# A change to a kernel

A Trainium2 kernel in raw Bass. Each change is traced through the code before it is run; then its result is given, and at the end why.

## The inputs

From the reference program:

~~~python
kernel_name = 'mk_hybrid_d1_jaxref_r8_9e6b59'
~~~

The reference program's inputs, by name, type and shape:

~~~text
L0_attn_a_x: float32 [8, 256, 256]
L0_attn_a_w_qkv: float32 [256, 768]
L0_attn_a_w_out: float32 [256, 256]
L0_attn_a_q_gain: float32 [16]
L0_attn_b_key: float32 [2, 256, 256]
L0_attn_b_value: float32 [2, 256, 256]
L0_attn_b_Wqkv: float32 [768, 256]
L0_attn_b_Wproj: float32 [256, 256]
L0_attn_b_bproj: float32 [256]
L0_ffn_router_w: float32 [256, 64]
L0_ffn_router_bias: float32 [64]
L0_ffn_wg: float32 [64, 256, 64]
L0_ffn_wu: float32 [64, 256, 64]
L0_ffn_wd: float32 [64, 64, 256]
L0_ffn_swg: float32 [2, 256, 256]
L0_ffn_swu: float32 [2, 256, 256]
L0_ffn_swd: float32 [2, 256, 256]
~~~

## The kernel

This version passes the check below. Parts that the changes do not touch are left out, as marked.

~~~python
from contextlib import ExitStack
import numpy as np
import concourse.bass as bass
from concourse import mybir
F32 = mybir.dt.float32
BF16 = mybir.dt.bfloat16
I32 = mybir.dt.int32
U32 = mybir.dt.uint32
ALU = mybir.AluOpType
ACT = mybir.ActivationFunctionType
AX = mybir.AxisListType
P = 128
B, S, D = 8, 256, 256
NT = B * S // P
TB = S // P
KC = D // P
H, HD = 16, 16
VW = 32
E, FF, K = 64, 64, 4
SH = 512
SC = SH // P
TERMS = [(0, 0), (0, 1), (1, 0), (1, 1), (0, 2), (2, 0)]
KR = len(TERMS) * HD
KM = KR + 24
NTILE = B * S * K // P + E
SLOTS = NTILE * P
EPS_LN, EPS_UNIT = 1e-5, 1e-6
GRING, ERING = 2 * TB * K, 8
class Signal:
    def __init__(self, sem, per_run):
        self.sem, self.per_run = sem, per_run
    def __call__(self, run, count):
        value = count + run * self.per_run
        return self.sem, (max(value, 0) if isinstance(value, int) else value)
def pipeline(eng, items, depth, unroll, step):
    first = 2 * depth
    loops = (items - first) // unroll
    flags = lambda s: [0 <= s - d < items for d in range(depth + 1)]
    for s in range(first):
        step(s, s % unroll, flags(s))
    with eng.Fori(0, loops) as i:
        for j in range(unroll):
            step(i * unroll + (first + j), (first + j) % unroll, [True] * (depth + 1))
    for s in range(first + loops * unroll, items + depth):
        step(s, s % unroll, flags(s))
def build(nc, t):
    with ExitStack() as ctx:
        def sb(name, shape, dt=F32):
            return ctx.enter_context(nc.sbuf_tensor(name, shape, dt))
        def signal(name, per_run=0):
            return Signal(ctx.enter_context(nc.semaphore(name)), per_run)
        X = sb("X", [P, NT, D])
        stats = sb("stats", [P, NT, 6])
        mv = sb("mv", [P, NT, 2])
        ve = sb("ve", [P, NT])
        rstd = sb("rstd", [P, NT])
        bstats = sb("bstats", [P, TB, 6])
        bmv = sb("bmv", [P, TB, 2])
        bve = sb("bve", [P, TB])
        brstd = sb("brstd", [P, TB])
        mhalf = sb("mhalf", [P, NT])
        xn = sb("xn", [P, TB, D])
        xt = sb("xt", [P, KC, S])
        ident = sb("ident", [P, P])
        cb = sb("cb", [P, 5 * P], BF16)
        identb, mask_s, mask_t, ltri, onesb = (cb[:, i * P:(i + 1) * P] for i in range(5))
        hot = sb("hot", [P, H])
        mparts = sb("mparts", [P, 2, TB, 24], BF16)
        negmax = sb("negmax", [P, 2, S], BF16)
        rotm = sb("rotm", [P, P])
        headsum = sb("headsum", [P, 32])
        headsel = sb("headsel", [P, 2 * KC, P])
        cs = sb("cs", [P, 2, S])
        gain = sb("gain", [P, KC])
        wqk = [sb(f"wqk{r}", [P, KC, 2 * D]) for r in range(2)]
        wv = [sb(f"wv{r}", [P, KC, D]) for r in range(2)]
        wo = [sb(f"wo{r}", [P, KC, D]) for r in range(2)]
        bproj = sb("bproj", [P, D])
        rw = sb("rw", [P, KC, E])
        rb = sb("rb", [P, E])
        iot = sb("iot", [P, E])
        jcol = sb("jcol", [P, 1])
        swg = sb("swg", [P, KC, SH])
        swu = sb("swu", [P, KC, SH])
        swd = sb("swd", [P, SC, D])
        oh = sb("oh", [P, NT, K, E], BF16)
        rank = sb("rank", [P, NT, E])
        comb = sb("comb", [P, NT, K])
        slot = sb("slot", [P, NT, K], I32)
        te = sb("te", [1, P], I32)
        big = sb("big", [P, 2 * NT * D])
        v_all = big[:, 0:NT * D].rearrange("p (i h d) -> p i h d", i=NT, h=H)
        xn_all = big[:, 0:NT * D].rearrange("p (i d) -> p i d", i=NT)
        xnt_all = big[:, NT * D:].rearrange("p (c n) -> p c n", c=KC)
        y_all = big[:, NT * D:].rearrange("p (i d) -> p i d", i=NT)
        arena = sb("arena", [P, 12288])
        qs = [arena[:, 4096 * i:4096 * i + 2048].bitcast(BF16).rearrange("p (h n) -> p h n", h=H) for i in range(3)]
        ks = [arena[:, 4096 * i + 2048:4096 * i + 4096].bitcast(BF16).rearrange("p (h n) -> p h n", h=H) for i in range(3)]
        cload = arena[:, 0:5 * P]
        wring = [arena[:, 384 * i:384 * i + 384] for i in range(ERING)]
        xpair = [arena[:, 3072 + 512 * i:3584 + 512 * i].rearrange("p (t d) -> p t d", t=2) for i in range(ERING // 2)]
        ypair = [arena[:, 5120 + 512 * i:5632 + 512 * i].rearrange("p (t d) -> p t d", t=2) for i in range(ERING // 2)]
        sth = arena[:, 7680:8704]
        sga = arena[:, 8704:9728]
        sg = [arena[:, 9728 + 1024 * i:10752 + 1024 * i].rearrange("p (c n) -> p c n", c=SC) for i in range(2)]
        gring = [big[:, NT * D + D * i:NT * D + D * (i + 1)] for i in range(GRING)]
        tmp = sb("tmp", [P, 8800])
        qr = [tmp[:, 0:1024], tmp[:, 1024:2048]]
        sq = tmp[:, 2048:3072]
        nrm = tmp[:, 3072:3328]
        rinv = tmp[:, 3328:3584]
        qf = [tmp[:, 3584:4608], tmp[:, 4608:5632]]
        res = tmp[:, 5632:6656]
        rt = tmp[:, 6656:7168]
        pt = [arena[:, 8192 + 1536 * i:9728 + 1536 * i].bitcast(BF16).rearrange("p (s n) -> p s n", s=3) for i in range(2)]
        prob = [tmp[:, 512 * i:512 * i + 512] for i in range(8)]
        vb = [tmp[:, 4096 + 1024 * i:5120 + 1024 * i].rearrange("p (t h w) -> p t h w", t=TB, h=H) for i in range(3)]
        ot = [tmp[:, 7168 + 256 * i:7424 + 256 * i] for i in range(2)]
        yrow = tmp[:, 7680:8192]
        yt = tmp[:, 8192:8704]
        ybuf = [arena[:, 512 * i:512 * i + 512] for i in range(2)]
        ytb = [arena[:, 1024 + 512 * i:1536 + 512 * i] for i in range(2)]
        mx = tmp[:, 8704:8752].rearrange("p (a h) -> p a h", h=H)
        rs = tmp[:, 8752:8760]
        rem = tmp[:, 8760:8776]
        lb = tmp[:, 0:128]
        nmx = tmp[:, 128:130]
        m8 = tmp[:, 144:160]
        i8 = tmp[:, 160:176].bitcast(U32)
        idxf = tmp[:, 176:184]
        gk = tmp[:, 184:192]
        gs = tmp[:, 192:194]
        gr = tmp[:, 194:196]
        ex = tmp[:, 2304:2304 + NT * E].rearrange("p (i e) -> p i e", i=NT)
        prod = tmp[:, 512:1536]
        msk = [tmp[:, 1536:1600].bitcast(BF16), tmp[:, 256:320].bitcast(BF16)]
        cum = [tmp[:, 1600:1632].bitcast(BF16), tmp[:, 320:352].bitcast(BF16)]
        cumh = tmp[:, 352:384].bitcast(BF16)
        cnt_i = tmp[:, 1664:1728].bitcast(I32)
        ntf = tmp[:, 1728:1792]
        incl = tmp[:, 1792:1856]
        base = tmp[:, 1856:1920]
        one64 = tmp[:, 1920:1984]
        cmp = tmp[:, 1984:2048]
        tef = tmp[:, 2048:2049]
        slotf = tmp[:, 2052:2068]
        slotmap = tmp[:, 4096:5120]
        xdt = [tmp[:, 5120 + 256 * i:5376 + 256 * i].rearrange("p (c n) -> p c n", c=KC) for i in range(2)]
        eth = [tmp[:, 5632 + 64 * i:5696 + 64 * i] for i in range(2)]
        eg = [tmp[:, 5760 + 64 * i:5824 + 64 * i] for i in range(2)]
        eh = [tmp[:, 5888 + 128 * i:6016 + 128 * i] for i in range(4)]
        eht = [tmp[:, 6400 + 128 * i:6528 + 128 * i] for i in range(2)]
        zero = sb("zero", [P, D])
        ps = [ctx.enter_context(nc.psum_tensor(f"ps{i}", [P, 512], F32)) for i in range(8)]
        cload_in = signal("cload_in")
        consts_in, later_in, x_in = signal("consts_in"), signal("later_in"), [signal(f"x_in{q}") for q in range(4)]
        cast_done, setup_done = signal("cast_done"), signal("setup_done")
        phase_end = signal("phase_end")
        stat_done = signal("stat_done")
        ve_ready, rstd_ready = signal("ve_ready", 2), signal("rstd_ready", 4)
        xn_ready, xT_done, xt_ready = signal("xn_ready", 16), signal("xT_done", 8), signal("xt_ready", 8)
        qk_done, qk_raw = signal("qk_done", 16), signal("qk_raw", 16)
        v_done, v_out = signal("v_done", 8), signal("v_out", 8)
        sq_ready, ss_done, nrm_ready = signal("sq_ready"), signal("ss_done"), signal("nrm_ready")
        rinv_ready, spread_done, qn_ready, rot_done = signal("rinv_ready"), signal("spread_done"), signal("qn_ready"), signal("rot_done")
        rope_ready, qf_ready = signal("rope_ready"), signal("qf_ready")
        p1_ready, res_ready, p2_ready, p3_ready = (signal(n, 8) for n in ("p1_ready", "res_ready", "p2_ready", "p3_ready"))
        parts_stored = [signal(f"parts_stored{i}", 16 * 8 * B // 2) for i in range(2)]
        stack_in = [signal(f"stack_in{i}", 16 * len(TERMS) * 2 * (3 if i < 2 else 2)) for i in range(3)]
        vb_ready, vpad = signal("vb_ready", 8), signal("vpad", 1)
        s1_done, mx_ready, mT_done = signal("s1_done", 128), signal("mx_ready", 128), signal("mT_done", 16)
        hi_ready, rem_ready, mid_ready, lo_ready = (signal(n, 16) for n in ("hi_ready", "rem_ready", "mid_ready", "lo_ready"))
        both_ready = signal("both_ready")
        neg_out, neg_spread = signal("neg_out", 16), signal("neg_spread", 16)
        hot_in, hot_ready = signal("hot_in"), signal("hot_ready", 3)
        s2_done, exp_ready, pv_done = signal("s2_done", 128), signal("exp_ready", 128), signal("pv_done", 32)
        ot_ready, oT_done, rs_ready, y_ready = (signal(n, 32) for n in ("ot_ready", "oT_done", "rs_ready", "y_ready"))
        yT_done, yt_ready, op_done, x_added = (signal(n) for n in ("yT_done", "yt_ready", "op_done", "x_added"))
        rn_ready, rT_done, rt_ready, rcopy_done = signal("rn_ready", 16), signal("rT_done", 8), signal("rt_ready", 8), signal("rcopy_done", 8)
        lg_read = signal("lg_read", 8)
        xnt_ready, gate = signal("xnt_ready", 8), signal("gate", 4 * B)
        lg_done, nmx_ready, ex_ready = signal("lg_done", 8), signal("nmx_ready", 8), signal("ex_ready", 8)
        topk = signal("topk")
        msk_ready, rank_done, rank_out = signal("msk_ready", 8), signal("rank_done", 8), signal("rank_out", 8)
        cum_ready, cnt_done = signal("cum_ready", 8), signal("cnt_done", 1)
        slot_ready, tef_ready, teT_done, te_ready = signal("slot_ready", 4), signal("tef_ready", 1), signal("teT_done", 1), signal("te_ready", 1)
        zeroed, scattered = signal("zeroed"), signal("scattered", 16 * NT * K)
        gu_done, sth_ready, sga_ready, sg_ready = signal("gu_done", 16), signal("sth_ready", 16), signal("sga_ready", 16), signal("sg_ready", 16)
        sd_done, sx_added = signal("sd_done", 8), signal("sx_added", 8)
        w_in = [signal(f"w_in{i}", 16 * NTILE // ERING) for i in range(ERING)]
        xd_in = [signal(f"xd_in{i}", 16 * NTILE // ERING) for i in range(ERING // 2)]
        y_out = [signal(f"y_out{i}", 16 * NTILE // ERING) for i in range(ERING // 2)]
        eT_done, ext_ready, egu_done, eth_ready = (signal(n, NTILE) for n in ("eT_done", "ext_ready", "egu_done", "eth_ready"))
        eg_ready, eh_ready, hT_done, eht_ready = (signal(n, NTILE) for n in ("eg_ready", "eh_ready", "hT_done", "eht_ready"))
        ed_done, ya_ready, yv_ready = (signal(n, NTILE) for n in ("ed_done", "ya_ready", "yv_ready"))
        g_in = [signal(f"g_in{i}", 16 * NT * K // GRING) for i in range(GRING)]
        g_used = signal("g_used", NT * K)
        bstat_done, baggr_done = signal("bstat_done"), signal("baggr_done")
        bve_ready, brstd_ready, stored = signal("bve_ready"), signal("brstd_ready"), signal("stored")
        FIRST = ("ident", "rotm", "headsum", "headsel", "cs", "gain", "wqk0", "wv0")
        CONSTS = [(cload, "cload"), (ident[:, :], "ident"), (rotm[:, :], "rotm"), (headsum[:, :], "headsum"), (headsel[:, :, :], "headsel"),
                  (cs[:, :, :], "cs"), (gain[:, :], "gain"), (bproj[:, :], "bproj"), (rw[:, :, :], "rw"),
                  (rb[:, :], "rb"), (iot[:, :], "iot"), (jcol[:, :], "jcol"), (swg[:, :, :], "swg"),
                  (swu[:, :, :], "swu"), (swd[:, :, :], "swd")]
        for r in range(2):
            CONSTS += [(wqk[r][:, :, :], f"wqk{r}"), (wv[r][:, :, :], f"wv{r}"), (wo[r][:, :, :], f"wo{r}")]
        x_tiles = t["x"].rearrange("b (t p) d -> p (b t) d", p=P)
        out_tiles = t["out"].rearrange("b (t p) d -> p (b t) d", p=P)
        parts = t["parts"]
        xd, yd = t["xd"], t["yd"]
        epsu = sb("epsu", [P, 1])[:, :]
        bias_added, stat_a = signal("bias_added"), signal("stat_a", 2 * B)
        yb_ready, yT1_done, yt1_ready, op1_done, x1_added = (signal(n) for n in ("yb_ready", "yT1_done", "yt1_ready", "op1_done", "x1_added"))
        stat_b, settled = signal("stat_b"), signal("settled")
        cum0, cum_half, disp = signal("cum0"), signal("cum_half", 8), signal("disp")
        disp_base = [0]
        block = ctx.enter_context(nc.Block())
        barriers = {}
        def barrier(e, name):
            barriers[name] = barriers.get(name, 0) + 1
            e.drain().then_inc(phase_end.sem, 1)
            e.wait_ge(phase_end.sem, 3 * barriers[name])
        def stored_count(j, i):
            return 16 * max(j // ERING, 0) if isinstance(j, int) else (j - i) * (16 // ERING)
        def down_bank(i, half):
            return ps[((5, 6), (7, 1))[i % 2][half]]
        def score_bank(n):
            return ps[(0, 1, 5)[n % 3]]
        def causal(r):
            return r == 0
        @block.sync
        def _(sp):
            for q in range(4):
                sp.dma_start(X[:, q * NT // 4:(q + 1) * NT // 4, :], x_tiles[:, q * NT // 4:(q + 1) * NT // 4, :]).then_inc(x_in[q].sem, 16)
            for dst, name in CONSTS:
                if name in FIRST:
                    sp.dma_start(dst, t[name]).then_inc(consts_in.sem, 16)
            def clear_tiles(b):
                n = NTILE // B
                sp.dma_start(xd.rearrange("(p a) d -> p a d", a=NTILE)[:, bass.ds(b * n, n), :],
                             zero[:, :].rearrange("p (a d) -> p a d", a=1).broadcast_to([P, n, D])).then_inc(zeroed.sem, 16)
            for part in range(3):
                for half in range(2):
                    sp.dma_start(hot[KR + 8 * part:KR + 8 * part + 8, 8 * half:8 * half + 8], t["ident"][0:8, 0:8]).then_inc(hot_in.sem, 16)
            sp.wait_ge(setup_done.sem, 1)
            for r in range(2):
                def store_parts(b):
                    sp.wait_ge(*p3_ready(r, b + 1))
                    dst = parts[b].rearrange("s q n -> (s q) n").rearrange("(d k h) n -> h d k n", d=HD, h=8)
                    for h8 in range(8):
                        sp.dma_start(dst[h8], pt[b % 2][HD * h8:HD * h8 + HD].rearrange("p s (c n) -> p (s c) n", c=4)
                                     ).then_inc(parts_stored[b % 2].sem, 16)
                def load_stack(b):
                    for side, dst in ((0, qs[b % 3]), (1, ks[b % 3])):
                        for n, term in enumerate(TERMS):
                            src = parts[b].rearrange("s q n -> (s q) n").rearrange("(d k h) n -> k d h n", d=HD, h=H)[term[side] * 2 + side]
                            sp.dma_start(dst[HD * n:HD * n + HD, :, :], src).then_inc(stack_in[b % 3].sem, 16)
                store_parts(0)
                store_parts(1)
                sp.wait_ge(cast_done.sem, 1)
                for b in range(2):
                    sp.wait_ge(*parts_stored[b](r, 128))
                    load_stack(b)
                for b in range(2, B):
                    store_parts(b)
                for i in range(2):
                    sp.wait_ge(*parts_stored[i](r, 128 * B // 2))
                for b in range(2, B):
                    if b >= 3:
                        sp.wait_ge(*s2_done(r, (b - 2) * H))
                    load_stack(b)
                    if r == 0:
                        clear_tiles(b)
                if r == 0:
                    clear_tiles(0)
                    clear_tiles(1)
                def load_weights(j, i):
                    ev = sp.value_load(te[0:1, bass.ds(j, 1)], min_val=0, max_val=E - 1)
                    sp.dma_start(wring[i], t["we"][bass.ds(ev, 1)].rearrange("a p n -> p (a n)")).then_inc(w_in[i].sem, 16)
                sp.wait_ge(*te_ready(r, 1))
                for j in range(ERING):
                    load_weights(j, j)
                with sp.Fori(0, NTILE // ERING - 1) as it:
                    for i in range(ERING):
                        j = it * ERING + (ERING + i)
                        sp.wait_ge(*ed_done(r, j - (ERING - 1)))
                        load_weights(j, i)
            for i in range(0, NT, TB):
                sp.wait_ge(*g_used(1, (i + TB) * K))
                sp.dma_start(out_tiles[:, i:i + TB, :], X[:, i:i + TB, :]).then_inc(stored.sem, 16)
            sp.wait_ge(stored.sem, 16 * NT // TB)
        @block.gpsimd
        def _(pool):
            pool.memset(mhalf[:, :], -0.5).then_inc(vpad.sem, 1)
            pool.wait_ge(vpad.sem, 1)
            def rsqrt_variance(run, n):
                pool.wait_ge(*ve_ready(run, n))
                for tiles in (slice(0, TB), slice(TB, NT)):
                    pool.tensor_tensor(rstd[:, tiles], ve[:, tiles], mhalf[:, tiles], ALU.pow).then_inc(rstd_ready.sem, 1)
            for r in range(2):
                if r == 0:
                    rsqrt_variance(r, 1)
                    pool.wait_ge(cload_in.sem, 16)
                    pool.tensor_copy(cb[:, :], cload).then_inc(cast_done.sem, 1)
                def mark_heads(i):
                    pool.tensor_copy(ks[i][KR:KM, :, :], hot[KR:KM, :].rearrange("p (h o) -> p h o", o=1).broadcast_to([KM - KR, H, S])
                                     ).then_inc(hot_ready.sem, 1)
                if r == 0:
                    pool.wait_ge(cast_done.sem, 1)
                    pool.wait_ge(hot_in.sem, 16 * 6)
                else:
                    pool.wait_ge(brstd_ready.sem, B)
                mark_heads(0)
                mark_heads(1)
                pool.wait_ge(*hot_ready(r, 2))
                pool.wait_ge(*v_out(r, 8))
                pool.wait_ge(*p3_ready(r, B))
                for i in range(3):
                    pool.memset(vb[i][:, :, :, HD:HD + 1], 1.0)
                    pool.memset(vb[i][:, :, :, HD + 1:VW], 0.0).then_inc(vpad.sem, 1)
                pool.wait_ge(vpad.sem, 1 + 3 * (r + 1))
                def copy_v(b):
                    if b >= 2:
                        pool.wait_ge(*neg_spread(r, b * 2 - 2))
                    if b >= 3:
                        pool.wait_ge(*pv_done(r, (b - 2) * 4))
                    pool.tensor_copy(vb[b % 3][:, :, :, 0:HD], v_all[:, b * TB:(b + 1) * TB, :, :]).then_inc(vb_ready.sem, 1)
                def spread_maxima(b, q):
                    pool.wait_ge(*neg_out(r, b * 2 + q + 1))
                    pool.wait_ge(*vb_ready(r, min(b + 2, B)))
                    pool.tensor_copy(qs[b % 3][KR:KM, 8 * q:8 * q + 8, :],
                                     negmax[KR:KM, q:q + 1, :].broadcast_to([KM - KR, 8, S])).then_inc(neg_spread.sem, 1)
                copy_v(0)
                copy_v(1)
                for s in range(B + 1):
                    if s >= 1:
                        spread_maxima(s - 1, 1)
                        if s + 1 < B:
                            copy_v(s + 1)
                    if s < B:
                        spread_maxima(s, 0)
                    if s == 0:
                        for i in range(2):
                            pool.wait_ge(*parts_stored[i](r, 128 * B // 2))
                        mark_heads(2)
                pool.wait_ge(*neg_spread(r, 2 * B))
                if r == 1:
                    pool.wait_ge(*y_ready(r, 32))
                    for b in range(2):
                        pool.tensor_copy(ybuf[b].rearrange("p (t d) -> p t d", t=TB), y_all[:, b * TB:b * TB + TB, :]).then_inc(yb_ready.sem, 1)
                    with pool.Fori(0, (B - 2) // 2) as it:
                        for j in range(2):
                            b = it * 2 + (2 + j)
                            pool.wait_ge(yT1_done.sem, b - 1)
                            pool.tensor_copy(ybuf[j].rearrange("p (t d) -> p t d", t=TB), y_all[:, bass.ds(b * TB, TB), :]).then_inc(yb_ready.sem, 1)
                rsqrt_variance(r, 2 - r)
                with pool.Fori(0, B) as b:
                    pool.wait_ge(*rn_ready(r, 2 * b + 2))
                    pool.tensor_copy(xn_all[:, bass.ds(b * TB, TB), :], xn[:, :, :]).then_inc(rcopy_done.sem, 1)
                pool.wait_ge(zeroed.sem, 16 * B)
                pool.wait_ge(*rcopy_done(r, B))
                for i in range(NT):
                    if i % 4 == 0:
                        pool.wait_ge(*slot_ready(r, i // 4 + 1))
                    for k in range(K):
                        pool.indirect_dma_start(xd[:, :], bass.IndirectOffsetOnAxis(ap=slot[:, i, k:k + 1], axis=0),
                                                xn_all[:, i, :], None).then_inc(scattered.sem, 16)
                PAIRS, PR = NTILE // 2, ERING // 2
                def load_rows(q, i):
                    pool.dma_start(xpair[i], xd[bass.ds(q * 2 * P, 2 * P), :].rearrange("(t p) d -> p t d", p=P)).then_inc(xd_in[i].sem, 16)
                def store_results(q, i):
                    pool.wait_ge(*ya_ready(r, q * 2 + 2))
                    pool.wait_ge(*yv_ready(r, q * 2 + 2))
                    pool.dma_start(yd[bass.ds(q * 2 * P, 2 * P), :].rearrange("(t p) d -> p t d", p=P), ypair[i]).then_inc(y_out[i].sem, 16)
                pool.wait_ge(*scattered(r, 16 * NT * K))
                for q in range(PR):
                    load_rows(q, q)
                with pool.Fori(0, PAIRS // PR - 1) as it:
                    for i in range(PR):
                        q = it * PR + i
                        pool.wait_ge(*eT_done(r, q * 2 + 2))
                        load_rows(q + PR, i)
                        store_results(q, i)
                for i in range(PR):
                    store_results(PAIRS - PR + i, i)
                for i in range(ERING // 2):
                    pool.wait_ge(*y_out[i](r, 16 * NTILE // ERING))
                def batch_rstd(b):
                    pool.wait_ge(bve_ready.sem, b + 1)
                    pool.tensor_tensor(brstd[:, :], bve[:, :], mhalf[:, 0:TB], ALU.pow).then_inc(brstd_ready.sem, 1)
                for b in range(B):
                    for m in range(TB * K):
                        n = b * TB * K + m
                        if n >= GRING:
                            pool.wait_ge(*g_used(r, n - GRING + 1))
                        pool.indirect_dma_start(gring[n % GRING], None, yd[:, :],
                                                bass.IndirectOffsetOnAxis(ap=slot[:, b * TB + m % TB, m // TB:m // TB + 1], axis=0)
                                                ).then_inc(g_in[n % GRING].sem, 16)
                    if r == 0 and b:
                        batch_rstd(b - 1)
                if r == 0:
                    batch_rstd(B - 1)
        @block.tensor
        def _(pe):
            pe.wait_ge(consts_in.sem, 16 * len(FIRST))
            for r in range(2):
                barrier(pe, "pe")
                def project_step(s, i, has):
                    if has[0]:
                        pe.wait_ge(*xn_ready(r, s * 2 + 2))
                        pe.wait_ge(*xt_ready(r, s))
                        for tt in range(TB):
                            for c in range(KC):
                                mm = pe.transpose(ps[0][:, c * S + tt * P:c * S + tt * P + P],
                                                  xn[:, tt, c * P:(c + 1) * P], ident[:, :])
                        mm.then_inc(xT_done.sem, 1)
                    if has[1] and r == 0:
                        pe.wait_ge(sq_ready.sem, s)
                        pe.wait_ge(nrm_ready.sem, s - 1)
                        for c in range(2 * KC):
                            mm = pe.matmul(ps[4][32 * c:32 * c + 32, 0:S], headsum[:, :], sq[:, c * S:(c + 1) * S],
                                           start=True, stop=True)
                        mm.then_inc(ss_done.sem, 1)
                    if has[0]:
                        pe.wait_ge(*xt_ready(r, s + 1))
                        for side in range(2):
                            pe.wait_ge(*qk_raw(r, s * 2))
                            for j in range(2):
                                col = side * D + j * P
                                for c in range(KC):
                                    mm = pe.matmul(ps[1 + side][:, j * S:(j + 1) * S], wqk[r][:, c, col:col + P],
                                                   xt[:, c, :], start=(c == 0), stop=(c == KC - 1))
                            mm.then_inc(qk_done.sem, 1)
                    if has[1] and r == 0:
                        pe.wait_ge(rinv_ready.sem, s)
                        pe.wait_ge(qn_ready.sem, (s - 1) * 3)
                        for c in range(2 * KC):
                            mm = pe.matmul(ps[5 + c // 2 * 2][:, c % 2 * S:c % 2 * S + S], headsel[:, c, :], rinv,
                                           start=True, stop=True)
                        mm.then_inc(spread_done.sem, 1)
                    if has[0]:
                        pe.wait_ge(*v_out(r, s))
                        for tt in range(TB):
                            for c in range(KC):
                                mm = pe.matmul(ps[3][:, tt * D:(tt + 1) * D], xt[:, c, tt * P:(tt + 1) * P],
                                               wv[r][:, c, :], start=(c == 0), stop=(c == KC - 1))
                        mm.then_inc(v_done.sem, 1)
                    if has[1] and r == 0:
                        pe.wait_ge(qn_ready.sem, s * 3)
                        pe.wait_ge(rope_ready.sem, (s - 1) * 2)
                        for side in range(2):
                            mm = pe.matmul(ps[6][:, side * S:(side + 1) * S], rotm[:, :],
                                           qf[1 - i][:, side * 512:side * 512 + S], start=True, stop=True)
                        mm.then_inc(rot_done.sem, 1)
                pipeline(pe, B, 2 - r, 2, project_step)
                barrier(pe, "pe")
                if r == 0:
                    pe.wait_ge(cast_done.sem, 1)
                    pe.wait_ge(later_in.sem, 16 * (len(CONSTS) - len(FIRST) - 1))
                def scores(b, h):
                    i, n = b % 3, b * H + h
                    if h == 0:
                        pe.wait_ge(*stack_in[i](r, 16 * len(TERMS) * 2 * (b // 3 + 1)))
                    pe.wait_ge(*mx_ready(r, n - 2))
                    bank = score_bank(n)
                    for tt in range(TB):
                        keys = (tt + 1) * P if causal(r) else S
                        at = tt * P if causal(r) else tt * S
                        mm = pe.matmul(bank[:, at:at + keys], qs[i][0:KR, h, tt * P:(tt + 1) * P],
                                       ks[i][0:KR, h, 0:keys], start=True, stop=not causal(r))
                        if causal(r):
                            mm = pe.matmul(bank[:, at + keys - P:at + keys], identb, mask_s, start=False, stop=True)
                    mm.then_inc(s1_done.sem, 1)
                def probs(b, h):
                    i = b % 3
# ... lines 476 to 501 left out
                def turn_group(b, g):
                    pe.wait_ge(*ot_ready(r, b * 4 + g + 1))
                    pe.wait_ge(*y_ready(r, b * 4 + g))
                    if r == 0 and g == 0:
                        pe.wait_ge(yt_ready.sem, b)
                    for tt in range(TB):
                        mm = pe.transpose(ps[6][:, tt * P:(tt + 1) * P], ot[g % 2][:, tt * P:(tt + 1) * P], ident[:, :])
                    mm.then_inc(oT_done.sem, 1)
                def turn_output(b):
                    pe.wait_ge(*y_ready(r, b * 4 + 4))
                    for tt in range(TB):
                        for c in range(KC):
                            mm = pe.transpose(ps[6][:, c * S + tt * P:c * S + tt * P + P],
                                              yrow[:, tt * D + c * P:tt * D + (c + 1) * P], ident[:, :])
                    mm.then_inc(yT_done.sem, 1)
                def output(b):
                    pe.wait_ge(yt_ready.sem, b + 1)
                    pe.wait_ge(*neg_out(r, min(2 * b + 4, 2 * B)))
                    for tt in range(TB):
                        for c in range(KC):
                            mm = pe.matmul(ps[7][:, tt * D:(tt + 1) * D], yt[:, c * S + tt * P:c * S + tt * P + P],
                                           wo[r][:, c, :], start=(c == 0), stop=(c == KC - 1))
                    mm.then_inc(op_done.sem, 1)
                def turn_maxima(b, q):
                    pe.wait_ge(*lo_ready(r, b * 2 + q + 1))
                    pe.wait_ge(*neg_out(r, b * 2 + q))
                    if r == 0 and q == 0:
                        pe.wait_ge(x_added.sem, max(b - 1, 0))
                    for tt in range(TB):
                        mm = pe.matmul(ps[7][KR:KM, tt * P:(tt + 1) * P], mparts[:, q, tt, :], identb, start=True, stop=True)
                    mm.then_inc(mT_done.sem, 1)
# ... lines 533 to 611 left out
                def shared_step(s, i, has):
                    for half in range(2):
                        if has[0]:
                            pe.wait_ge(*sg_ready(r, s * 2 + half if half == 0 else s * 2))
                            for w, bank in ((swg, ps[half]), (swu, ps[2 + half])):
                                for j in range(2):
                                    ch = half * 2 + j
                                    for c in range(KC):
                                        mm = pe.matmul(bank[:, j * S:(j + 1) * S], w[:, c, ch * P:(ch + 1) * P],
                                                       xnt_all[:, c, bass.ds(s * S, S)], start=(c == 0), stop=(c == KC - 1))
                            mm.then_inc(gu_done.sem, 1)
                    if isinstance(s, int) and s == 0:
# ... lines 624 to 635 left out
                def expert_step(s, i, has):
                    i %= ERING
                    if has[0]:
                        j = s
                        pe.wait_ge(*xd_in[i // 2](r, ring_count(j, i)))
                        pe.wait_ge(*ext_ready(r, j))
                        for c in range(KC):
                            mm = pe.transpose(ps[0][:, c * P:(c + 1) * P], xpair[i // 2][:, i % 2, c * P:(c + 1) * P], ident[:, :])
                        mm.then_inc(eT_done.sem, 1)
                    if has[1]:
                        j, i1 = s - 1, (i - 1) % ERING
                        pe.wait_ge(*w_in[i1](r, ring_count(j, i1)))
                        pe.wait_ge(*ext_ready(r, j + 1))
                        pe.wait_ge(*eh_ready(r, j - 1 if not isinstance(j, int) or j else 0))
                        for c in range(KC):
                            mm = pe.matmul(ps[2 + i1 % 2][:, 0:2 * FF], xdt[i1 % 2][:, c, :], wring[i1][:, c * 128:(c + 1) * 128],
                                           start=(c == 0), stop=(c == KC - 1))
                        mm.then_inc(egu_done.sem, 1)
# ... lines 654 to 658 left out
                    if has[4]:
# ... lines 660 to 663 left out
                        for half in range(2):
                            mm = pe.matmul(down_bank(i4, half)[:, 0:P], eht[i4 % 2][64 * half:64 * half + 64, :],
                                           wring[i4][64 * half:64 * half + 64, 256:384], start=True, stop=True)
                        mm.then_inc(ed_done.sem, 1)
                def ring_count(j, i):
                    return 16 * (j // ERING + 1) if isinstance(j, int) else (j - i + ERING) * (16 // ERING)
                pipeline(pe, NTILE, 4, 2 * ERING, expert_step)
        @block.scalar
        def _(act):
            def copy(dst, src):
                return act.activation(dst, src, ACT.Copy)
# ... lines 675 to 679 left out
            for r in range(2):
                barrier(act, "act")
                def project_step(s, i, has):
# ... lines 683 to 710 left out
                    if has[0]:
# ... lines 712 to 717 left out
                        act.wait_ge(*v_done(r, s + 1))
                        copy(v_all[:, bass.ds(s * TB, TB), :, :].rearrange("p t h d -> p (t h d)"), ps[3][:, :]).then_inc(v_out.sem, 1)
                def first_part(n, k, src):
                    act.wait_ge(*parts_stored[k](r, (n - (k if not isinstance(n, int) else n % 2)) * 64))
                    copy(pt[k][:, 0, :], src).then_inc(p1_ready.sem, 1)
                def second_part(n, k):
                    act.wait_ge(*res_ready(r, n + 1))
                    copy(pt[k][:, 1, :], res).then_inc(p2_ready.sem, 1)
                def before(n, per):
                    return max((n - 1) * per, 0) if isinstance(n, int) else (n - 1) * per
                pipeline(act, B, 2 - r, 2, project_step)
                barrier(act, "act")
                def take_turned(b):
                    act.wait_ge(yT_done.sem, b + 1)
                    act.wait_ge(op_done.sem, b)
                    copy(yt, ps[6][:, :]).then_inc(yt_ready.sem, 1)
                def take_maxima(b, q):
                    act.wait_ge(*mT_done(r, b * 2 + q + 1))
                    act.wait_ge(*neg_spread(r, b * 2 + q - 1))
                    copy(negmax[KR:KM, q, :], ps[7][KR:KM, 0:S]).then_inc(neg_out.sem, 1)
                def take_group(b, g):
                    act.wait_ge(*pv_done(r, b * 4 + g + 1))
                    act.wait_ge(*oT_done(r, b * 4 + g - 1))
                    copy(ot[g % 2], ps[4][:, g % 2 * S:g % 2 * S + S]).then_inc(ot_ready.sem, 1)
                def exponent(b, h):
                    act.wait_ge(*s2_done(r, b * H + h + 1))
                    if h % 4 == 0:
                        act.wait_ge(*pv_done(r, b * 4 + h // 4 - 1))
                    n = S + P if causal(r) else 2 * S
                    act.activation(prob[h % 8][:, 0:n], ps[2 + h % 2][:, 0:n], ACT.Exp).then_inc(exp_ready.sem, 1)
# ... lines 748 to 763 left out
                    def output_step(s, i, has):
                        if has[0]:
                            act.wait_ge(yT1_done.sem, s + 1)
                            act.wait_ge(op1_done.sem, s - 1 if not isinstance(s, int) or s else 0)
                            copy(ytb[i], ps[0][:, :]).then_inc(yt1_ready.sem, 1)
# ... lines 769 to 771 left out
                def route_step(s, i, has):
                    if has[0]:
                        act.wait_ge(*rT_done(r, s + 1))
                        act.wait_ge(*lg_done(r, s))
                        copy(xt[:, :, :].rearrange("p c n -> p (c n)"), ps[0][:, :]).then_inc(rt_ready.sem, 1)
                        copy(xnt_all[:, :, bass.ds(s * S, S)], ps[0][:, :].rearrange("p (c n) -> p c n", c=KC)).then_inc(xnt_ready.sem, 1)
                    if has[1]:
                        act.wait_ge(*nmx_ready(r, s))
                        for tt in range(TB):
                            ins = act.activation(ex[:, bass.ds((s - 1) * TB + tt, 1), :].rearrange("p a e -> p (a e)"), ps[1 + (1 - i)][:, tt * E:(tt + 1) * E],
                                                 ACT.Exp, bias=nmx[:, tt:tt + 1])
                        ins.then_inc(ex_ready.sem, 1)
                        act.wait_ge(*rank_done(r, s))
                        copy(rank[:, bass.ds((s - 1) * TB, TB), :],
                             ps[3][:, 0:2 * E].rearrange("p (t e) -> p t e", t=TB)).then_inc(rank_out.sem, 1)
                pipeline(act, B, 1, 2, route_step)
                def shared_step(s, i, has):
                    if has[0]:
                        for half in range(2):
                            act.wait_ge(*gu_done(r, s * 2 + half + 1))
                            act.wait_ge(*sga_ready(r, s * 2))
                            act.activation(sth[:, half * 512:(half + 1) * 512], ps[half][:, :], ACT.Tanh,
                                           scale=0.5).then_inc(sth_ready.sem, 1)
# ... lines 795 to 814 left out
        def _(dve):
# ... lines 816 to 827 left out
            def settle():
                dve.sem_inc(settled.sem, 1)
            def make_rstd(r, n):
                dve.tensor_scalar(ve[:, :], mv[:, :, 1], EPS_LN, None, ALU.add).then_inc(ve_ready.sem, 1)
            def wait_rstd(r, n, b):
                if isinstance(b, int) and b < 2:
                    dve.wait_ge(*rstd_ready(r, 2 * n - 1 + b))
            def normalise(b, done):
                for tt in range(TB):
                    at = bass.ds(b * TB + tt, 1)
                    dve.tensor_scalar(xn[:, tt, :], X[:, at, :].rearrange("p a d -> p (a d)"),
                                      mv[:, at, 0:1].rearrange("p a o -> p (a o)"), rstd[:, at],
                                      ALU.subtract, ALU.mult).then_inc(done.sem, 1)
            def combine(run, b, i):
                for m in range(TB * K):
                    k, tt = m // TB, m % TB
                    dve.wait_ge(*g_in[i * TB * K + m](run, 16 * (b // 2 + 1) if isinstance(b, int) else (b - i + 2) * 8))
                    if k:
                        dve.wait_ge(*g_used(run, b * TB * K + (m - 1)))
                        settle()
                    at = bass.ds(b * TB + tt, 1)
                    xr = X[:, at, :].rearrange("p a d -> p (a d)")
                    dve.scalar_tensor_tensor(out=xr, in0=gring[i * TB * K + m], scalar=comb[:, at, k:k + 1].rearrange("p a o -> p (a o)"),
                                             in1=xr, op0=ALU.mult, op1=ALU.add).then_inc(g_used.sem, 1)
            def batch_norm(b):
                dve.wait_ge(*g_used(0, (b + 1) * TB * K))
                settle()
                for tt in range(TB):
                    dve.bn_stats(bstats[:, tt, :], X[:, bass.ds(b * TB + tt, 1), :].rearrange("p a d -> p (a d)")).then_inc(bstat_done.sem, 1)
                dve.wait_ge(bstat_done.sem, (b + 1) * TB)
                settle()
# ... lines 859 to 865 left out
                for tt in range(TB):
                    dve.tensor_scalar(xn[:, tt, :], X[:, bass.ds(b * TB + tt, 1), :].rearrange("p a d -> p (a d)"),
                                      bmv[:, tt, 0:1], brstd[:, tt:tt + 1], ALU.subtract, ALU.mult).then_inc(xn_ready.sem, 1)
            for r in range(2):
# ... lines 870 to 872 left out
                def project_step(s, i, has):
# ... lines 874 to 897 left out
                    if has[last]:
# ... lines 899 to 904 left out
                        if r == 1:
                            xb = X[:, bass.ds((s - 1) * TB, TB), :]
                            dve.wait_ge(*xn_ready(r, s * 2))
                            dve.tensor_tensor(xb, xb, bproj[:, :].rearrange("p (a d) -> p a d", a=1).broadcast_to([P, TB, D]),
# ... lines 909 to 937 left out
                def maximum(b, h):
                    bank = score_bank(b * H + h)
                    dve.wait_ge(*s1_done(r, b * H + h + 1))
                    if causal(r):
                        ins = dve.tensor_reduce(mx[:, :, h], bank[:, 0:3 * P].rearrange("p (a n) -> p a n", a=3), AX.X, ALU.max, negate=True)
                    else:
                        ins = dve.tensor_reduce(mx[:, 0:TB, h], bank[:, :].rearrange("p (t n) -> p t n", t=TB), AX.X, ALU.max, negate=True)
                    ins.then_inc(mx_ready.sem, 1)
# ... lines 946 to 963 left out
                def add_out(s, added, out):
                    b = s - 1
                    xb = X[:, bass.ds(b * TB, TB), :]
                    dve.tensor_tensor(xb, xb, out[:, :].rearrange("p (t d) -> p t d", t=TB), ALU.add).then_inc(added.sem, 1)
                    dve.wait_ge(added.sem, s)
                    settle()
                    for tt in range(TB):
                        dve.bn_stats(stats[:, bass.ds(b * TB + tt, 1), :].rearrange("p a o -> p (a o)"),
                                     X[:, bass.ds(b * TB + tt, 1), :].rearrange("p a d -> p (a d)")).then_inc(stat_a.sem, 1)
                for s in range(B + 2):
                    first, second, third = s < B, 1 <= s <= B, s >= 2
# ... lines 975 to 989 left out
                    def output_step(s, i, has):
                        if has[1]:
                            dve.wait_ge(op1_done.sem, s)
                            add_out(s, x1_added, ps[6 + i])
# ... lines 994 to 1006 left out
                CH = 7
                def route_step(s, i, has):
# ... lines 1009 to 1013 left out
                    if has[1]:
                        b, c0 = s - 1, (s - 1) * CH + r * (CH * B)
                        lg = ps[1 + (1 - i)][:, 0:2 * E].rearrange("p (t e) -> p t e", t=TB)
                        lb2 = lb.rearrange("p (t e) -> p t e", t=TB)
                        ohb = oh[:, bass.ds(b * TB, TB), :, :].rearrange("p t k e -> p (t k) e")
                        dve.wait_ge(*ex_ready(r, s - 1))
                        dve.wait_ge(*rank_done(r, s - 1))
# ... lines 1021 to 1041 left out
                        with nc.allow_low_precision("counts up to 4 are exact in bf16"):
                            dve.tensor_reduce(msk[1 - i].rearrange("p (t e) -> p t e", t=TB),
                                              oh[:, bass.ds(b * TB, TB), :, :].rearrange("p t k e -> p t e k"),
                                              AX.X, ALU.add).then_inc(msk_ready.sem, 1)
                        dve.wait_ge(*msk_ready(r, s))
# ... lines 1047 to 1052 left out
                def link(ins):
                    d[0] += 1
                    ins.then_inc(disp.sem, 1)
                    dve.wait_ge(disp.sem, disp_base[0] + d[0])
# ... lines 1057 to 1078 left out
                dve.wait_ge(*teT_done(r, 1))
                dve.tensor_copy(te[:, :], ps[5][0:1, 0:P]).then_inc(te_ready.sem, 1)
                disp_base[0] += d[0]
                def gates(b):
                    c0 = b * 4 + r * (4 * B)
                    ohb = oh[:, bass.ds(b * TB, TB), :, :].rearrange("p t k e -> p (t k) e")
                    pr = prod[:, 0:TB * K * E]
                    for tt in range(TB):
                        ins = dve.tensor_tensor(pr[:, tt * K * E:(tt + 1) * K * E].rearrange("p (k e) -> p k e", k=K), ohb[:, tt * K:(tt + 1) * K, :],
                                                ex[:, bass.ds(b * TB + tt, 1), :].broadcast_to([P, K, E]), ALU.mult)
                    ins.then_inc(gate.sem, 1)
                    dve.wait_ge(gate.sem, c0 + 1)
# ... lines 1091 to 1095 left out
                    dve.wait_ge(gate.sem, c0 + 4)
                    dve.tensor_tensor(comb[:, bass.ds(b * TB, TB), :], gk.rearrange("p (t k) -> p t k", t=TB),
                                      gr.rearrange("p (t o) -> p t o", o=1).broadcast_to([P, TB, K]), ALU.mult)
                def shared_step(s, i, has):
# ... lines 1100 to 1113 left out
                    if has[1]:
                        dve.wait_ge(*sd_done(r, s))
                        xb = X[:, bass.ds((s - 1) * TB, TB), :]
                        dve.tensor_tensor(xb, xb, ps[4][:, :].rearrange("p (t d) -> p t d", t=TB), ALU.add).then_inc(sx_added.sem, 1)
                pipeline(dve, B, 1, 2, shared_step)
# ... lines 1119 to 1147 left out
EVEN_FIRST = list(range(0, H, 2)) + list(range(1, H, 2))
def constants():
# ... lines 1150 to 1171 left out
    return dict(cload=cload, ident=eye, rotm=rotm, cs=cs, headsum=headsum, headsel=headsel,
                iot=np.tile(np.arange(E, dtype=np.float32), (P, 1)), jcol=np.arange(P, dtype=np.float32)[:, None])
def chunked(w):
    return w.reshape(-1, P, w.shape[1]).transpose(1, 0, 2)
def layout(v):
# ... lines 1177 to 1186 left out
    a["bproj"] = np.tile(g["L0_attn_b_bproj"], (P, 1))
    a["rw"], a["rb"] = chunked(g["L0_ffn_router_w"]), np.tile(g["L0_ffn_router_bias"], (P, 1))
# ... lines 1189 to 1192 left out
    wd = g["L0_ffn_wd"].reshape(E, FF, 2, P).transpose(0, 2, 1, 3).reshape(E, P, P)
    a["we"] = np.concatenate([gu, wd], axis=2)
    return {k: np.ascontiguousarray(x) for k, x in a.items()}
def kernel(**inputs):
# ... lines 1197 to 1200 left out
    t = {k[3:]: nc.dram_tensor(k, a.shape, F32, kind="ExternalInput").ap() for k, a in arrays.items()}
    t["out"] = nc.dram_tensor("out", (B, S, D), F32, kind="ExternalOutput").ap()
    t["parts"] = nc.dram_tensor("parts", (B, 3, 2 * D, S), BF16, kind="Internal").ap()
    t["xd"] = nc.dram_tensor("xd", (SLOTS, D), F32, kind="Internal").ap()
    t["yd"] = nc.dram_tensor("yd", (SLOTS, D), F32, kind="Internal").ap()
# ... lines 1206 to 1209 left out
~~~

## The check

Each version is built for the chip and then run in the instruction-level simulator with its race detector on. The run must end, and the outputs must be finite and agree with the reference within bounds. A version can fail by a data race, a semaphore race, a deadlock, NaN or inf, wrong values, a read of memory that it has not written, or a refusal by the build. The simulator fills memory that was never written with NaN and refuses most reads of bytes that still belong to an earlier tile.

## Change 1, to the kernel above

~~~diff
--- before.py
+++ after.py
@@ -275,8 +275,8 @@
                     clear_tiles(0)
                     clear_tiles(1)
                 def load_weights(j, i):
-                    ev = sp.value_load(te[0:1, bass.ds(j, 1)], min_val=0, max_val=E - 1)
-                    sp.dma_start(wring[i], t["we"][bass.ds(ev, 1)].rearrange("a p n -> p (a n)")).then_inc(w_in[i].sem, 16)
+                    ev = sp.value_load(te[0:1, bass.ds(j, 1)], min_val=0, max_val=E)
+                    sp.dma_start(wring[i], t["we"][bass.ds(ev & (E - 1), 1)].rearrange("a p n -> p (a n)"), cond=ev < E).then_inc(w_in[i].sem, 16)
                 sp.wait_ge(*te_ready(r, 1))
                 for j in range(ERING):
                     load_weights(j, j)
~~~

### Trace

1. The diff has one hunk, in `load_weights(j, i)` on the sync queue.
 - Line one raises the declared upper bound of `ev` from `E - 1` = 63 to `E` = 64. It reads the same int32 element `te[0, j]`.
 - Line two indexes `t["we"]` with `ev & (E - 1)` instead of `ev`, and adds `cond=ev < E`. It still writes `wring[i]` (arena columns 384i to 384i+384) and still carries `.then_inc(w_in[i].sem, 16)`. No shape, wait, bank or buffer changes.

2. Who writes `te` before the read? DVE runs `dve.tensor_copy(te[:, :], ps[5][0:1, 0:P]).then_inc(te_ready.sem, 1)`, and sync runs `sp.wait_ge(*te_ready(r, 1))` before the first load. `te` is [1, 128], and `j` covers 0..127: the prologue gives 0..7, the first loop trip 8..15, a middle trip such as it=7 gives 64..71, and it=14 gives 120..127. NTILE = 8*256*4/128 + 64 = 128, so every read is inside `te`. The wait is untouched.

3. Does the masked index stay in the table? `we` has E = 64 rows. For `ev` in 0..63, `ev & 63` equals `ev`. For 64 it is 0, so a row of the table is still addressed. Values 0, 31 and 63 give rows 0, 31 and 63, the same rows as before. E is a power of two, so no valid expert is remapped.

4. Can `ev` be 64 at all? The computation of `tef` is in the left-out lines 1057 to 1078. The old code declared `max_val=E - 1` and addressed `we[ev]` directly, where 64 would be one row past the table. That version passes on these inputs, which points to values of at most 63. Those writers are not in the diff. On that reading `ev < E` is true for all 128 tiles of both runs, and every DMA is issued as before.

5. Suppose a tail tile did hold 64; what would a skipped DMA do? Two questions arise: the semaphore and the stale bytes.
 - For the semaphore, PE waits `w_in[i1](r, ring_count(j, i1))`. Tile 0 needs 16, tile 8 needs 32, tile 72 (slot 0) needs 160, and tile 127 (slot 7) needs 256. `w_in` per run is 16*128/8 = 256. If a false condition dropped the increment, the counts would fall short and PE would stop. The Trainium skill does not say what a conditional DMA does to its semaphore. This is an open risk only if the condition is ever false.

6. For the stale bytes, routed rows number 8192 = 64*128, so at least 64 tiles are in use. A skip could only fall at j >= 64, when each ring slot already holds real weights from an earlier tile. The result rows of an unused tile are not in any `slot`, and the gathers read `yd` only through `slot`. Old finite weights on zeroed rows would therefore not enter `X`. Neither NaN nor an unwritten read follows there.

7. Is slot reuse still ordered? For j=8 the wait is `ed_done(r, 1)`; for j=71 it is 64; for j=127 it is 120. Each precedes the write into a slot whose last reader was tile j-8, whose down matmul increments `ed_done` at j-7. Both the gate/up and the down matmul of tile j-8 are covered, since PE matmuls complete in order under "TensorE: Matmul & The Clock Gate" in the Trainium skill. The condition only removes writes, so it adds no conflict.

8. Are the new operands legal? The queue is sync, a hardware-DGE issuer, and the transfer is plain F32 to F32 of [128, 384]. The mask and comparison work on a scalar loaded on the same engine. A range analysis needs `ev & 63` to be bounded by 63; if it bounded the AND by its left operand, 64, a slice check would refuse row 64. The printed code has no other bitwise index or `cond`, so this remains a build risk. Nothing printed forbids it.

9. The neighbours on the sync queue keep their order: `value_load`, then the DMA, then the next `ed_done` wait. Two register expressions are added per load, reused across 8 unrolled bodies. The final `g_used` waits and `stored` count do not involve them.

10. Weighing: with `ev` at most 63 the change reduces to the old loads, with the same rows, order and increments. The riskiest new item is `cond=ev < E`, closed for the values by the old direct index `bass.ds(ev, 1)` within 64 rows. What remains is a build refusal of the expression, then a hang if a false condition loses its 16. The forecast is that the version passes.

Verdict before the run: it passes the check (chance of passing: 71 in 100).

### Result

The version passed the check.

## Why change 1 passed

A near version read memory that it had not written, or went out of bounds:

~~~text
RuntimeError: Attempt to read data for sbuf tensor live (id: 47) accessed memory that's uninitialized
~~~

From that version to this one:

~~~diff
--- before.py
+++ after.py
@@ -89,5 +89,4 @@
         slot = sb("slot", [P, NT, K], I32)
         te = sb("te", [1, P], I32)
-        live = sb("live", [1, P], I32)
         big = sb("big", [P, 2 * NT * D])
         v_all = big[:, 0:NT * D].rearrange("p (i h d) -> p i h d", i=NT, h=H)
@@ -277,7 +276,6 @@
                     clear_tiles(1)
                 def load_weights(j, i):
-                    ev = sp.value_load(te[0:1, bass.ds(j, 1)], min_val=0, max_val=E - 1)
-                    lv = sp.value_load(live[0:1, bass.ds(j, 1)], min_val=0, max_val=1)
-                    sp.dma_start(wring[i], t["we"][bass.ds(ev, 1)].rearrange("a p n -> p (a n)"), cond=lv).then_inc(w_in[i].sem, 16)
+                    ev = sp.value_load(te[0:1, bass.ds(j, 1)], min_val=0, max_val=E)
+                    sp.dma_start(wring[i], t["we"][bass.ds(ev & (E - 1), 1)].rearrange("a p n -> p (a n)"), cond=ev < E).then_inc(w_in[i].sem, 16)
                 sp.wait_ge(*te_ready(r, 1))
                 for j in range(ERING):
@@ -370,6 +368,5 @@
                 PAIRS, PR = NTILE // 2, ERING // 2
                 def load_rows(q, i):
-                    lv = pool.value_load(live[0:1, bass.ds(q * 2, 1)], min_val=0, max_val=1)
-                    pool.dma_start(xpair[i], xd[bass.ds(q * 2 * P, 2 * P), :].rearrange("(t p) d -> p t d", p=P), cond=lv).then_inc(xd_in[i].sem, 16)
+                    pool.dma_start(xpair[i], xd[bass.ds(q * 2 * P, 2 * P), :].rearrange("(t p) d -> p t d", p=P)).then_inc(xd_in[i].sem, 16)
                 def store_results(q, i):
                     pool.wait_ge(*ya_ready(r, q * 2 + 2))
~~~

The easiest place to break is the value that drives the address and the condition of each weight load. This version takes both from one word, `ev`, read from `te`. DVE writes all of `te` with `dve.tensor_copy(te[:, :], ps[5][0:1, 0:P]).then_inc(te_ready.sem, 1)`, and sync passes `sp.wait_ge(*te_ready(r, 1))` before its first load. With j running from 0 to 127, every read falls inside the 128 written words. The mask `ev & (E - 1)` keeps the row within 0..63 even for a value of 64.

The near version took its condition from a second tensor, `live`. The message names that tensor as uninitialized. The lines that differ allocate `live` and read it in `load_weights` and `load_rows`; none of them writes it, and no printed line of this version does. The printed Pool lines hold no wait on `te_ready` at all. Which of the two reads stopped the run is not named. The rule, that a read of unwritten memory by a `value_load` like these is refused, comes from the check and the message. Here `live` is gone and `load_rows` is unconditional again.

The trace in hindsight. Step 2 decided it: it names the writer of `te`, the wait and the index range; `live` was indexed within its 128 words too, but it had no writer. One detail of step 6 is false: it speaks of zeroed rows, but `clear_tiles` runs only when `r == 0`, so in the second run the rows of an unused tile of `xd` may still hold rows scattered in the first. That such rows do not enter `X` does not need zeros, since the gathers read `yd` only through `slot`. The result settles the build doubt of step 8: the masked index, the comparison and `cond` are accepted. It does not show whether `ev` ever reached 64, so the semaphore question of step 5 stays open. Step 4 inferred at most 63 from the earlier pass, while the lines that compute `tef` are left out. Step 6 relied on `slot` values whose computation is also left out.

To carry over. When a DMA gains a condition loaded from on-chip memory, find the instruction that writes that exact tensor over every index read, and the wait that puts it before the load on each issuing engine.
